# A change to a kernel

A Trainium2 kernel in raw Bass. Each change is traced through the code before it is run; then its result is given, and at the end why.

## The inputs

From the reference program:

~~~python
kernel_name = 'mk_flamingo_gated_d1_seqx_r8_66e871'
~~~

The reference program's inputs, by name, type and shape:

~~~text
x: float32 [8, 256, 128]
ctx_1024: float32 [8, 64, 128]
g_xattn: float32 [1]
g_ffn: float32 [1]
L0_xattn_Wq: float32 [128, 128]
L0_xattn_bq: float32 [128]
L0_xattn_Wk: float32 [128, 128]
L0_xattn_bk: float32 [128]
L0_xattn_Wv: float32 [128, 128]
L0_xattn_bv: float32 [128]
L0_xattn_Wo: float32 [128, 128]
L0_xattn_bo: float32 [128]
L0_ffn_w_router: float32 [128, 8]
L0_ffn_w1: float32 [8, 128, 512]
L0_ffn_b1: float32 [8, 512]
L0_ffn_w2: float32 [8, 512, 128]
L0_ffn_b2: float32 [8, 128]
~~~

## The kernel

This version passes the check below. Parts that the changes do not touch are left out, as marked.

~~~python
import concourse.bass as bass
import numpy as np
from concourse import mybir
from contextlib import ExitStack
F32 = mybir.dt.float32
BF16 = mybir.dt.bfloat16
I32 = mybir.dt.int32
U32 = mybir.dt.uint32
ALU = mybir.AluOpType
ACT = mybir.ActivationFunctionType
AX = mybir.AxisListType
P = 128
B, S, D = 8, 256, 128
N = 64
HEADS = 16
HD = D // HEADS
TOPK = 32
E_N = 8
F = 512
FC = F // P
TILES = B * S // P
PAIRS = HEADS // 2
VW = 2 * HD + 2
SCALE = float(HD) ** -0.5
NEG = -3.0e38
DROP = -float(2 ** 100)
HN = N // 2
HALF = TOPK // 2
# ... lines 29 to 31 left out
CHUNKS = 2
CT = TILES // CHUNKS
UNITS = CT + E_N - 1
RINGS = (4, 6)
PLACES = (range(0, 4), range(4, 10))
TURN_FIRST = 1
WW = 2 * F + FC + D
# ... lines 39 to 46 left out
FIRST_UNITS = 10
TILE_UNITS = 2 * (TILES - FIRST_UNITS)
def build(nc, t):
    ctx = ExitStack()
    with ctx:
        def sb(name, shape, dt=F32):
            return ctx.enter_context(nc.sbuf_tensor(name, shape, dt))
        def ps(name, shape):
            return ctx.enter_context(nc.psum_tensor(name, shape, F32))
# ... lines 56 to 66 left out
        ones_col = sb("ones_col", [P, 1])
        removed_weight = sb("removed_weight", [P, 1])
# ... lines 69 to 78 left out
        bq = sb("bq", [P, 1])
# ... lines 80 to 85 left out
        kb = sb("kb", [P, B, HEADS, N])
        vb = sb("vb", [P, B, PAIRS, VW])
        stats = sb("stats", [P, 2, 6])
        mv = sb("mv", [P, 2, 2])
        rstd = sb("rstd", [P, 2, 3])
        xn = sb("xn", [P, 2, D])
        xn_t = sb("xn_t", [P, 2, P])
        q_t = sb("q_t", [P, 2, P])
        s_sb = sb("s_sb", [P, 2, HEADS, N])
        hi = sb("hi", [P, HEADS, HN])
        pairs = sb("pairs", [P, 2, 2 * HEADS, HN])
        rest = sb("rest", [P, 2 * HEADS, HN])
        ranks = sb("ranks", [P, 2 * HEADS, HALF])
        cross = sb("cross", [P, HEADS, HALF])
        limit = sb("limit", [P, HEADS])
        row_max = sb("row_max", [P, 2, HEADS])
        z_sb = sb("z_sb", [P, 2, PAIRS, P])
        drop = sb("drop", [P, 2, HEADS, N], BF16)
        top_mark = sb("top_mark", [P, 2 * HEADS, HN], BF16)
        count = sb("count", [P, 3])
# ... lines 106 to 110 left out
        p_t = sb("p_t", [P, PAIRS, P])
        rden = sb("rden", [P, HEADS])
        cn = sb("cn", [P, D])
        c_t = sb("c_t", [P, P])
# ... lines 115 to 118 left out
        xn2 = sb("xn2", [P, 2, D])
        xn2_all = sb("xn2_all", [P, TILES, D])
# ... lines 121 to 124 left out
        dl = sb("dl", [P, 8])
        el = sb("el", [P, 8])
        esum = sb("esum", [P, 1])
        share = sb("share", [P, 1])
        share_all = sb("share_all", [P, TILES])
        chosen = sb("chosen", [P, TILES, E_N], BF16)
        before = sb("before", [P, P], BF16)
# ... lines 132 to 140 left out
        slot = sb("slot", [P, CHUNKS, CT], U32)
        past = sb("past", [1, UNITS, E_N])
        expert_f = sb("expert_f", [1, UNITS])
        expert = sb("expert", [1, CHUNKS, UNITS], I32)
        zeros = sb("zeros", [P, D])
        w_ring = sb("w_ring", [P, sum(RINGS), WW])
        xs_ring = sb("xs_ring", [P, sum(RINGS), D])
        xs_t = sb("xs_t", [P, 2, P])
        h_t = sb("h_t", [P, 2, FC, P])
# ... lines 150 to 158 stand in the diff
        ps_total = ps_front[:, 384 + CT * E_N:384 + (CT + 1) * E_N]
        ps_att = ps("ps_att", [P, 512])
        ps_pv = ps_att[:, 0:PAIRS * VW].rearrange("p (j v) -> p j v", v=VW)
        ps_c = ps_x2 = ps_att[:, 144:272]
        ps_o = ps_att[:, 272:400]
        ps_l = ps_att[:, 400:408]
        ps_count = ps_att[0:1, 408:410]
        x_first, x_rest = sem("x_first"), sem("x_rest")
        w_q, w_kv, w_v, w_late, w_moe, consts_in = sem("w_q"), sem("w_kv"), sem("w_v"), sem("w_late"), sem("w_moe"), sem("consts_in")
        consts_set, gate_ready = sem("consts_set"), sem("gate_ready")
        k_mm, k_ready, kb_zero, kb_ready = sem("k_mm"), sem("k_ready"), sem("kb_zero"), sem("kb_ready")
        v_mm, vb_zero, v_ready = sem("v_mm"), sem("vb_zero"), sem("v_ready")
        st1_raw, st1, var1, rsq1, r1 = sem("st1_raw"), sem("st1"), sem("var1"), sem("rsq1"), sem("r1")
        xn_ready, xt_mm, xt_ready, q_mm, q_ready = sem("xn_ready"), sem("xt_mm"), sem("xt_ready"), sem("q_mm"), sem("q_ready")
        s_mm, s_ready = sem("s_mm"), sem("s_ready")
        paired, max_ready, negated = sem("paired"), sem("max_ready"), sem("negated")
        found, marked, penalised, removed = sem("found"), sem("marked"), sem("penalised"), sem("removed")
        crossed, limit_ready, drop_ready, z_ready = sem("crossed"), sem("limit_ready"), sem("drop_ready"), sem("z_ready")
        count_mm, count_read, drop_ok = sem("count_mm"), sem("count_read"), sem("drop_ok")
        drop_id_set, p_mm, pt_ready = sem("drop_id_set"), sem("p_mm"), sem("pt_ready")
        pv_mm, rden_ready, cn_ready, c_mm, ct_ready, o_mm = sem("pv_mm"), sem("rden_ready"), sem("cn_ready"), sem("c_mm"), sem("ct_ready"), sem("o_mm")
        x1_ready = sem("x1_ready")
        st2_raw, st2, var2, rsq2, r2 = sem("st2_raw"), sem("st2"), sem("var2"), sem("rsq2"), sem("r2")
        xn2_kept = sem("xn2_kept")
        xn2_ready, x2_mm, x2_ready, l_mm = sem("xn2_ready"), sem("x2_mm"), sem("x2_ready"), sem("l_mm")
        top_ready, dl_ready, el_ready, idx_ready = sem("top_ready"), sem("dl_ready"), sem("el_ready"), sem("idx_ready")
# ... lines 185 to 190 left out
        xs_mm, xs_ready, h_mm, h_ready, y_mm, y_ready = (sem("xs_mm"), sem("xs_ready"), sem("h_mm"), sem("h_ready"),
                                                        sem("y_mm"), sem("y_ready"))
        out_ready, stored = sem("out_ready"), sem("stored")
        y_out = [sem(f"y_out{ch}") for ch in range(CHUNKS)]
        y_in = [[sem(f"y_in{ch}_{tt}") for tt in range(CT)] for ch in range(CHUNKS)]
        block = ctx.enter_context(nc.Block())
        class Unit:
            def __init__(self, chunk, turn, r, even=0):
                self.chunk, self.slot, self.uses = chunk, PLACES[chunk][r], turn + 1
# ... lines 200 to 205 stand in the diff
            def go(eng):
                def peeled(k):
                    j = 2 * (k - FIRST_UNITS)
                    js = range(j, j + 2) if FIRST_UNITS <= k < TILES else ()
                    step_of(k, k % 2, k, k // 2, [unit(0, j) for j in js])
                k = first
                for a, b in LOOPS:
                    for k in range(k, min(a, last)):
# ... lines 214 to 220 left out
                for k in range(k, last):
                    peeled(k)
            return go
        def units_after(eng, rows, hidden, out):
            first = [unit(0, j) for j in range(TILE_UNITS, UNITS)] + [unit(1, j) for j in range(TURN_FIRST)]
            last = [unit(1, j) for j in range(TURN_FIRST + 2 * RINGS[1], UNITS)]
# ... lines 227 to 244 left out
        def has(k, lag):
            return k is None or 0 <= k - lag < TILES
        def later(k, lag, n):
            return k is None or k - lag >= n
        @block.sync
        def _(sp):
            sp.dma_start(x_all[:, 0:2, :], t["x"][:, 0:2, :]).then_inc(x_first, 16)
            sp.dma_start(const[:], t["const"]).then_inc(consts_in, 16)
            sp.dma_start(wq[:], t["wq"]).then_inc(w_q, 16)
            sp.dma_start(bq[:], t["bq"]).then_inc(w_q, 16)
            sp.wait_ge(k_ready, 1)
            sp.dma_start(x_all[:, 2:TILES, :], t["x"][:, 2:TILES, :]).then_inc(x_rest, 16)
            sp.wait_ge(zeros_set, 1)
            sp.wait_ge(s_ready, 1)
            for ch in range(CHUNKS):
                sp.dma_start(t["xs"][ch].rearrange("(j p) d -> p j d", p=P),
                             zeros[:].unsqueeze(1).to_broadcast([P, UNITS, D])).then_inc(cleared, 16)
# ... lines 262 to 303 left out
            sp.wait_ge(stored, 16 * TILES // 2)
        @block.gpsimd
        def _(pool):
# ... lines 307 to 309 left out
            nc.gpsimd.memset(ones_col[:], 1.0).then_inc(consts_set, 1)
            nc.gpsimd.memset(ones_bf[:], 1.0).then_inc(consts_set, 1)
            nc.gpsimd.memset(lowest[:], NEG).then_inc(consts_set, 1)
            nc.gpsimd.memset(removed_weight[:], DROPPED / REMOVED).then_inc(consts_set, 1)
# ... lines 314 to 321 left out
            def rsqrt(st_sem, var_sem, rsq_sem, r_sem, mv_, r_, n):
                pool.wait_ge(st_sem, n + 1)
                pool.nop(nofuse=True)
                nc.gpsimd.tensor_scalar(r_[:, 2:3], mv_[:, 1:2], EPS, None, ALU.add).then_inc(var_sem, 1)
                pool.wait_ge(var_sem, n + 1)
                nc.gpsimd.tensor_tensor(r_[:, 0:1], r_[:, 2:3], half_neg[:], ALU.pow).then_inc(rsq_sem, 1)
                pool.wait_ge(rsq_sem, n + 1)
                pool.nop(nofuse=True)
                nc.gpsimd.tensor_scalar(r_[:, 1:2], mv_[:, 0:1], r_[:, 0:1], -1.0, ALU.mult, ALU.mult).then_inc(r_sem, 1)
            def spread_keys(b):
                nc.gpsimd.tensor_tensor(kb[:, b, :, :], k_t[:, b, :].unsqueeze(1).to_broadcast([P, HEADS, N]),
                                        head_mask.unsqueeze(2).to_broadcast([P, HEADS, N]),
                                        ALU.mult).then_inc(kb_ready, 1)
            def scatter(ch, tiles):
                pool.wait_ge(cleared, 16 * CHUNKS)
                pool.wait_ge(slot_ready, ch + 1)
                pool.wait_ge(xn2_kept, CT * (ch + 1))
                for tt in tiles:
                    nc.gpsimd.indirect_dma_start(
                        t["xs"][ch], bass.IndirectOffsetOnAxis(slot[:, ch, tt:tt + 1], 0),
                        xn2_all[:, ch * CT + tt, :], None).then_inc(scattered, 16)
            def gather(ch):
                pool.wait_ge(y_out[ch], 16 * UNITS)
                for tt in range(CT):
                    nc.gpsimd.indirect_dma_start(
                        y_back[:, ch, tt, :], None, t["ys"][ch],
                        bass.IndirectOffsetOnAxis(slot[:, ch, tt:tt + 1], 0)).then_inc(y_in[ch][tt], 16)
            def take_out(k, par, side):
                rows = slice(side * HEADS, side * HEADS + HEADS)
                pool.wait_ge(marked, 2 * k + 1 + side)
                pool.nop(nofuse=True)
                nc.gpsimd.tensor_tensor(rest[:, rows, :], top_mark[:, rows, :], lowest[:].unsqueeze(2).to_broadcast([P, HEADS, HN]),
                                        ALU.mult).then_inc(penalised, 1)
                pool.wait_ge(penalised, 2 * k + 1 + side)
                nc.gpsimd.tensor_tensor(rest[:, rows, :], rest[:, rows, :], pairs[:, par, rows, :], ALU.add).then_inc(removed, 1)
            def step(k, par, kk, half, units):
# ... lines 358 to 363 stand in the diff
                        pool.wait_ge(p_mm, k - 1)
                    nc.gpsimd.tensor_tensor(z_sb[:, par].rearrange("p j (h n) -> p (j h) n", h=2), s_sb[:, par],
                                            row_max[:, par].unsqueeze(2).to_broadcast([P, HEADS, N]),
                                            ALU.subtract).then_inc(z_ready, 1)
                if has(kk, 2):
# ... lines 369 to 383 stand in the diff
                    scatter(0, range(CT // 2, CT))
            run(step, -2, TILES + 2)(pool)
            scatter(1, range(CT))
            gather(0)
            gather(1)
        @block.scalar
        def _(act):
# ... lines 391 to 393 left out
            act.dma_start(ctx_twice[:], t["ctx"].unsqueeze(2).to_broadcast([P, B, 2, N])).then_inc(w_v, 16)
# ... lines 395 to 400 left out
            for free_two in (xs_ready, h_ready, y_ready):
                act.sem_inc(free_two, 2)
            def norm(xin, r_, out, r_sem, n, out_sem):
                act.wait_ge(r_sem, n + 1)
                nc.scalar.activation(out, xin, ACT.Identity, scale=r_[:, 0:1], bias=r_[:, 1:2]).then_inc(out_sem, 1)
            def unit_rows(u):
                act.wait_ge(xs_mm, u.n + 1)
                act.wait_ge(h_mm, u.n + 1)
                nc.scalar.activation(xs_t[:, u.par, :], ps_xs, ACT.Copy).then_inc(xs_ready, 1)
            def unit_hidden(u):
# ... lines 411 to 422 stand in the diff
                sel, att, rou = has(kk, 0), has(kk, 1), has(kk, 2)
                u = units or [None, None]
                if u[0]:
                    unit_rows(u[0])
                if rou:
                    if later(kk, 2, 1):
                        act.wait_ge(xn2_kept, k - 2)
                    norm(x1_all[:, bass.ds(k - 2, 1), :], rstd2, xn2[:, par, :], r2, k - 2, xn2_ready)
# ... lines 431 to 441 stand in the diff
                    act.wait_ge(dl_ready, k - 1)
                    nc.scalar.activation(el[:], dl[:], ACT.Exp, accum_out=esum[:]).then_inc(el_ready, 1)
                if u[1]:
                    unit_rows(u[1])
                if att:
                    act.wait_ge(c_mm, k)
                    if later(kk, 1, 1):
                        act.wait_ge(o_mm, k - 1)
# ... lines 450 to 461 stand in the diff
                    norm(x_all[:, bass.ds(k + 2, 1), :], rstd[:, par, :], xn[:, par, :], r1, k + 2, xn_ready)
                if kk == -2:
# ... lines 464 to 490 stand in the diff
                    for hh in range(2):
                        rows = slice(64 * hh, 64 * hh + 64)
                        src = ps_p[rows, :, :].rearrange("p b (j h d) -> p b j h d", h=2, d=HD)[:, :, :, hh, :]
                        nc.scalar.activation(vb[rows, :, :, hh * HD:hh * HD + HD], src, ACT.Copy).then_inc(v_ready, 1)
                    act.wait_ge(w_late, 64)
                    nc.scalar.activation(tg[:], gates[:], ACT.Tanh).then_inc(gate_ready, 1)
            run(step, -2, TILES + 2)(act)
            units_after(act, unit_rows, unit_hidden, unit_out)
        @block.vector
        def _(dve):
            def find(k, par, r, side):
                src = rest[:] if r else pairs[:, par]
                for g in range(side * HEADS, side * HEADS + HEADS):
                    last = nc.vector.max(ranks[:, g, 8 * r:8 * r + 8], src[:, g, :])
                last.then_inc(found, 1)
            def mark(k, par, side):
                rows = slice(side * HEADS, side * HEADS + HEADS)
                dve.wait_ge(found, 4 * k + 1 + side)
                if side == 0 and later(k if type(k) is int else None, 0, 1):
                    dve.wait_ge(count_mm, k)
                nc.vector.scalar_tensor_tensor(top_mark[:, rows, :], pairs[:, par, rows, :], 0.0,
                                               ranks[:, rows, 7:8].to_broadcast([P, HEADS, HN]),
                                               ALU.add, ALU.is_ge, accum_out=count[:, side:side + 1]).then_inc(marked, 1)
# ... lines 514 to 526 left out
            def check_ties(k, par, kk):
                if not has(kk, 1):
                    return
                nxt = (par + 1) % 2
# ... lines 531 to 535 left out
                dve.sem_inc(drop_ok, 1)
            def dispatch(ch):
                p0 = PLANS * ch + 1
                dve.wait_ge(rank_mm, ch + 1)
                nc.vector.tensor_tensor(full[:], ps_total.unsqueeze(2).to_broadcast([P, E_N, CT]),
                                        edges.unsqueeze(1).to_broadcast([P, E_N, CT]), ALU.is_gt).then_inc(plan, 1)
                dve.wait_ge(plan, p0)
                nc.vector.tensor_reduce(n_units[:], full[:], AX.X, ALU.add).then_inc(plan, 1)
                dve.wait_ge(plan, p0 + 1)
                nc.vector.tensor_tensor(upto[:], n_units[:].unsqueeze(1).to_broadcast([P, E_N, E_N]),
                                        upto_mask.rearrange("p (a b) -> p a b", b=E_N), ALU.mult).then_inc(plan, 1)
                dve.wait_ge(plan, p0 + 2)
                nc.vector.tensor_reduce(last_unit[:], upto[:], AX.X, ALU.add).then_inc(plan, 1)
                dve.wait_ge(plan, p0 + 3)
                nc.vector.tensor_tensor(first_unit[:], last_unit[:], n_units[:], ALU.subtract).then_inc(plan, 1)
                dve.wait_ge(plan, p0 + 4)
                nc.vector.scalar_tensor_tensor(place[:], first_unit[:].unsqueeze(1).to_broadcast([P, CT, E_N]), float(P),
                                               ps_rank, ALU.mult, ALU.add).then_inc(plan, 1)
                dve.wait_ge(plan, PLANS * ch + PLACED)
                nc.vector.tensor_tensor(place_own[:], place[:], chosen[:, ch * CT:ch * CT + CT, :], ALU.mult).then_inc(plan, 1)
                dve.wait_ge(plan, p0 + 6)
                nc.vector.tensor_reduce(slot_f[:], place_own[:], AX.X, ALU.add).then_inc(plan, 1)
                nc.vector.tensor_tensor(past[:], last_unit[0:1, :].unsqueeze(1).to_broadcast([1, UNITS, E_N]),
                                        unit_no[0:1, :].unsqueeze(2).to_broadcast([1, UNITS, E_N]), ALU.is_le).then_inc(plan, 1)
                dve.wait_ge(plan, p0 + 7)
                nc.vector.tensor_copy(slot[:, ch, :], slot_f[:]).then_inc(slot_ready, 1)
                dve.wait_ge(plan, p0 + 8)
                nc.vector.tensor_reduce(expert_f[:], past[:], AX.X, ALU.add).then_inc(plan, 1)
                dve.wait_ge(plan, p0 + 9)
                nc.vector.tensor_scalar(expert[:, ch, :], expert_f[:], float(E_N - 1), None, ALU.min).then_inc(expert_ready, 1)
            def combine(ch):
                for tt in range(CT):
                    tile = ch * CT + tt
                    dve.wait_ge(y_in[ch][tt], 16)
                    nc.vector.scalar_tensor_tensor(y_back[:, ch, tt, :], y_back[:, ch, tt, :], share_all[:, tile:tile + 1],
                                                   x1_all[:, tile, :], ALU.mult, ALU.add).then_inc(out_ready, 1)
            def step(k, par, kk, half, units):
                nxt = (par + 1) % 2
                sel, att, rou, fr, nx = has(kk, 0), has(kk, 1), has(kk, 2), has(kk, -2), has(kk, -1)
                if sel:
                    dve.wait_ge(paired, 2 * k + 2)
# ... lines 577 to 579 left out
                if sel:
                    mark(k, par, 0)
                    dve.wait_ge(negated, k + 1)
# ... lines 583 to 590 left out
                if rou:
                    dve.wait_ge(top_ready, k - 1)
                    nc.vector.tensor_scalar(dl[:], top8[:], top8[:, 0:1], None, ALU.subtract).then_inc(dl_ready, 1)
                    nc.vector.max_index(idx8[:], top8[:], ps_l).then_inc(idx_ready, 1)
                if fr:
# ... lines 596 to 599 left out
                    if later(kk, -2, 2):
                        dve.wait_ge(r1, k + 1)
                    nc.vector.bn_stats(stats[:, par, :], x_all[:, bass.ds(k + 2, 1), :].rearrange("p a d -> p (a d)")
                                       ).then_inc(st1_raw, 1)
                if rou:
                    dve.wait_ge(idx_ready, k - 1)
                    nc.vector.tensor_copy(idxf[:], idx8[:, 0:1]).then_inc(idxf_ready, 1)
                if fr:
                    dve.wait_ge(st1_raw, k + 3)
                    dve.nop(nofuse=True)
                    nc.vector.bn_aggr(mv[:, par, :], stats[:, par, :]).then_inc(st1, 1)
                if rou:
                    dve.wait_ge(idxf_ready, k - 1)
                    nc.vector.tensor_scalar(chosen[:, bass.ds(k - 2, 1), :].rearrange("p a e -> p (a e)"), iota8, idxf[:],
                                            None, ALU.is_equal).then_inc(chosen_ready, 1)
                if sel:
                    dve.wait_ge(removed, 2 * k + 1)
                    dve.nop(nofuse=True)
                    find(k, par, 1, 0)
# ... lines 619 to 628 stand in the diff
                                            ).then_inc(share_ready, 1)
                if att:
                    dve.wait_ge(rden_ready, k)
                    nc.vector.tensor_tensor(cn[:].rearrange("p (j h d) -> p j h d", h=2, d=HD),
                                            ps_pv[:, :, 0:2 * HD].rearrange("p j (h d) -> p j h d", h=2),
                                            rden[:].rearrange("p (j h) -> p j h", h=2).unsqueeze(3).to_broadcast([P, PAIRS, 2, HD]),
# ... lines 635 to 651 stand in the diff
                        dve.wait_ge(gate_ready, 1)
                    x1 = x1_all[:, bass.ds(k - 1, 1), :].rearrange("p a d -> p (a d)")
# ... lines 654 to 688 stand in the diff
                    nc.vector.tensor_copy(before[:], const[:, C_BEFORE:C_BEFORE + P]).then_inc(before_set, 1)
            ties = ctx.enter_context(dve.register("ties"))
            run(step, -2, TILES + 2)(dve)
            dve.wait_ge(chosen_ready, TILES)
            dispatch(1)
            dve.wait_ge(share_ready, TILES)
# ... lines 695 to 697 left out
        def _(pe):
            def unit_rows(u, fronts):
                pe.wait_ge(xs_in[u.slot], u.uses * 16)
                pe.wait_ge(xs_ready, u.n + 2)
                pe.wait_ge(q_ready, fronts)
# ... lines 703 to 718 stand in the diff
                nc.tensor.matmul(y, ones_row[:], w_ring[0:1, u.slot, 2 * F + FC:WW], start=False, stop=True).then_inc(y_mm, 1)
            def rank(ch):
                pe.wait_ge(chosen_ready, CT * (ch + 1))
                pe.wait_ge(before_set, 1)
                pe.wait_ge(q_ready, min(CT * (ch + 1) + 3, TILES))
                pe.wait_ge(xs_ready, 2 + ch * TILE_UNITS)
                own = chosen[:, ch * CT:ch * CT + CT, :]
                nc.tensor.matmul(ps_rank, before[:], own, start=True, stop=False)
                for tt in range(CT - 1):
                    left = CT - 1 - tt
                    nc.tensor.matmul(ps_rank[:, tt + 1:CT, :], ones_bf[:],
                                     own[:, tt:tt + 1, :].to_broadcast([P, left, E_N]), start=False, stop=(left == 1))
                for tt in range(CT):
                    last = nc.tensor.matmul(ps_total, ones_bf[:], own[:, tt, :], start=(tt == 0), stop=(tt == CT - 1))
                last.then_inc(rank_mm, 1)
            def step(k, par, kk, half, units):
                nxt = (par + 1) % 2
                att, rou = has(kk, 1), has(kk, 2)
# ... lines 737 to 748 stand in the diff
                    pe.wait_ge(drop_ok, k)
# ... lines 750 to 756 stand in the diff
                                                drop_id[:], start=False, stop=True)
                    last.then_inc(p_mm, 1)
                if u[0]:
                    unit_hidden(u[0])
                if u[1]:
                    unit_rows(u[1], fronts)
                if att:
                    pe.wait_ge(pt_ready, k)
                    if later(kk, 1, 1):
                        pe.wait_ge(idx_ready, k - 1)
                    for j in range(PAIRS):
                        last = nc.tensor.matmul(ps_pv[:, j, :], p_t[:, j, :],
                                                vb[:, bass.ds(att_batch, 1), j, :].rearrange("p a v -> p (a v)"),
                                                start=True, stop=True)
                    last.then_inc(pv_mm, 1)
                if kk == CT + 1:
                    rank(0)
                if u[1]:
                    unit_hidden(u[1])
# ... lines 776 to 793 stand in the diff
                        pe.wait_ge(w_late, 64)
                    nc.tensor.matmul(ps_o, c_t[:], wo[:], start=True, stop=False)
# ... lines 796 to 806 stand in the diff
                        pe.wait_ge(q_ready, k + 2)
                    if units:
                        pe.wait_ge(xs_ready, units[-1].n + 3)
# ... lines 810 to 826 stand in the diff
                    last.then_inc(v_mm, 1)
            pe.sem_inc(h_mm, 2)
            pe.sem_inc(y_mm, 2)
            pe.wait_ge(w_kv, 48)
            nc.tensor.matmul(ps_s[:, 0:8, :], wk[:], ctx_t[:], start=True, stop=True).then_inc(k_mm, 1)
            pe.wait_ge(consts_in, 16)
            run(step, -2, TILES + 2)(pe)
            rank(1)
            pe.wait_ge(plan, PLANS + PLACED)
            units_after(pe, lambda u: unit_rows(u, TILES), unit_hidden, unit_out)
# ... lines 837 to 880 left out
~~~

## The check

Each version is built for the chip and then run in the instruction-level simulator with its race detector on. The run must end, and the outputs must be finite and agree with the reference within bounds. A version can fail by a data race, a semaphore race, a deadlock, NaN or inf, wrong values, a read of memory that it has not written, or a refusal by the build. The simulator fills memory that was never written with NaN and refuses most reads of bytes that still belong to an earlier tile.

## Change 1, to the kernel above

~~~diff
--- before.py
+++ after.py
@@ -150,9 +150,9 @@
         y_all = sb("y_all", [P, 2 * UNITS, D])
         y_back = x_all[:].rearrange("p (c t) d -> p c t d", c=CHUNKS)
         ps_s = ps("ps_s", [P, HEADS, N])
-        ps_p = ps_s[:].rearrange("p (j h) n -> p j (h n)", h=2)
-        ps_h = [ps(f"ps_h{i}", [P, FC, P]) for i in range(2)]
-        ps_y = [ps(f"ps_y{i}", [P, 512])[:, 0:D] for i in range(2)]
+        ps_p = ps("ps_p", [P, PAIRS, P])
+        ps_h = [ps("ps_h", [P, FC, P]), ps_s[:, 0:HEADS // 2, :].rearrange("p (c q) n -> p c (q n)", c=FC)]
+        ps_y = [ps("ps_y", [P, 512])[:, 0:D], ps_p[:, 0, :]]
         ps_front = ps("ps_front", [P, 512])
         ps_xt, ps_q, ps_xs = ps_front[:, 0:128], ps_front[:, 128:256], ps_front[:, 256:384]
         ps_rank = ps_front[:, 384:384 + CT * E_N].rearrange("p (t e) -> p t e", e=E_N)
@@ -200,6 +200,8 @@
                 self.j = turn * RINGS[chunk] + r
                 self.n = self.j + chunk * UNITS
                 self.par = even if type(turn) is not int else self.n % 2
+                beside_tiles = chunk == 0 and (type(turn) is not int or self.n < TILE_UNITS)
+                self.bank, self.back = (0, 1) if beside_tiles else (self.par, 2)
         def unit(chunk, j):
             return Unit(chunk, j // RINGS[chunk], j % RINGS[chunk])
         def run(step_of, first, last):
@@ -358,6 +360,15 @@
                 if has(kk, 0):
                     take_out(k, par, 0)
                     take_out(k, par, 1)
+                if kk == CT + 1:
+                    scatter(0, range(CT // 2))
+                if has(kk, -2):
+                    rsqrt(st1, var1, rsq1, r1, mv[:, par, :], rstd[:, par, :], k + 2)
+                if kk is not None:
+                    if kk == -2:
+                        pool.wait_ge(k_ready, 1)
+                    for b in range(2 * kk + 3, min(2 * kk + 5, B)) if kk > -2 else (0,):
+                        spread_keys(b)
                 if has(kk, 0):
                     pool.wait_ge(max_ready, k + 1)
                     if later(kk, 0, 2):
@@ -369,15 +380,6 @@
                     pool.wait_ge(xn2_ready, k - 1)
                     nc.gpsimd.tensor_copy(xn2_all[:, bass.ds(k - 2, 1), :].rearrange("p a d -> p (a d)"), xn2[:, par, :]
                                           ).then_inc(xn2_kept, 1)
-                if kk == CT + 1:
-                    scatter(0, range(CT // 2))
-                if has(kk, -2):
-                    rsqrt(st1, var1, rsq1, r1, mv[:, par, :], rstd[:, par, :], k + 2)
-                if kk is not None:
-                    if kk == -2:
-                        pool.wait_ge(k_ready, 1)
-                    for b in range(2 * kk + 3, min(2 * kk + 5, B)) if kk > -2 else (0,):
-                        spread_keys(b)
                 if has(kk, 1):
                     rsqrt(st2, var2, rsq2, r2, mv2[:], rstd2[:], k - 1)
                 if kk == CT + 1:
@@ -411,12 +413,12 @@
                 act.wait_ge(h_mm, u.n + 3)
                 act.wait_ge(y_mm, u.n + 1)
                 for c in range(FC):
-                    last = nc.scalar.activation(h_t[:, u.par, c, :], ps_h[u.par][:, c, :], ACT.Relu,
+                    last = nc.scalar.activation(h_t[:, u.par, c, :], ps_h[u.bank][:, c, :], ACT.Relu,
                                                 bias=w_ring[:, u.slot, 2 * F + c:2 * F + c + 1])
                 last.then_inc(h_ready, 1)
             def unit_out(u):
                 act.wait_ge(y_mm, u.n + 3)
-                nc.scalar.activation(y_all[:, bass.ds(u.n, 1), :].rearrange("p a d -> p (a d)"), ps_y[u.par], ACT.Copy
+                nc.scalar.activation(y_all[:, bass.ds(u.n, 1), :].rearrange("p a d -> p (a d)"), ps_y[u.bank], ACT.Copy
                                      ).then_inc(y_ready, 1)
             def step(k, par, kk, half, units):
                 nxt = (par + 1) % 2
@@ -431,11 +433,17 @@
                 if rou:
                     act.wait_ge(x2_mm, k - 1)
                     nc.scalar.activation(xn2_t[:], ps_x2, ACT.Copy).then_inc(x2_ready, 1)
+                if has(kk, -1):
+                    act.wait_ge(s_mm, k + 2)
+                    if later(kk, -1, 2):
+                        act.wait_ge(z_ready, k)
+                        act.wait_ge(drop_ok, k)
+                    nc.scalar.activation(s_sb[:, nxt], ps_s[:], ACT.Copy).then_inc(s_ready, 1)
                 if att:
                     act.wait_ge(p_mm, k)
                     if later(kk, 1, 1):
                         act.wait_ge(pv_mm, k - 1)
-                    nc.scalar.activation(p_t[:], ps_p, ACT.Exp, scale=SCALE).then_inc(pt_ready, 1)
+                    nc.scalar.activation(p_t[:], ps_p[:], ACT.Exp, scale=SCALE).then_inc(pt_ready, 1)
                 if u[0]:
                     unit_hidden(u[0])
                 if rou:
@@ -450,12 +458,6 @@
                     nc.scalar.activation(c_t[:], ps_c, ACT.Copy).then_inc(ct_ready, 1)
                 if u[1]:
                     unit_hidden(u[1])
-                if has(kk, -1):
-                    act.wait_ge(s_mm, k + 2)
-                    if later(kk, -1, 2):
-                        act.wait_ge(z_ready, k)
-                        act.wait_ge(drop_ok, k)
-                    nc.scalar.activation(s_sb[:, nxt], ps_s[:], ACT.Copy).then_inc(s_ready, 1)
                 if u[0]:
                     unit_out(u[0])
                 if has(kk, -2):
@@ -464,27 +466,27 @@
                     act.wait_ge(w_kv, 48)
                     act.wait_ge(k_mm, 1)
                     nc.scalar.activation(k_t[:], ps_s[:, 0:8, :], ACT.Identity, bias=bk[:]).then_inc(k_ready, 1)
+                if has(kk, -2):
+                    act.wait_ge(xt_mm, k + 3)
+                    nc.scalar.activation(xn_t[:, par, :], ps_xt, ACT.Copy).then_inc(xt_ready, 1)
+                if has(kk, -2):
+                    if kk == -2:
+                        act.wait_ge(w_q, 32)
+                    act.wait_ge(q_mm, k + 3)
+                    nc.scalar.activation(q_t[:, par, :], ps_q, ACT.Identity, bias=bq[:]).then_inc(q_ready, 1)
+                if has(kk, -1):
+                    act.wait_ge(paired, 2 * k + 3)
+                    if later(kk, -1, 2):
+                        act.wait_ge(removed, 2 * k)
+                    nc.scalar.activation(pairs[:, nxt, HEADS:2 * HEADS, :], hi[:], ACT.Copy, scale=-1.0).then_inc(negated, 1)
                 if sel:
                     act.wait_ge(count_mm, k + 1)
                     if later(kk, 0, 1):
                         act.wait_ge(drop_ok, k)
                     nc.scalar.activation(count_sq[:], ps_count, ACT.Square, bias=less_dropped[:], accum_out=count_off[:]
                                          ).then_inc(count_read, 1)
-                if has(kk, -2):
-                    act.wait_ge(xt_mm, k + 3)
-                    nc.scalar.activation(xn_t[:, par, :], ps_xt, ACT.Copy).then_inc(xt_ready, 1)
-                if has(kk, -1):
-                    act.wait_ge(paired, 2 * k + 3)
-                    if later(kk, -1, 2):
-                        act.wait_ge(removed, 2 * k)
-                    nc.scalar.activation(pairs[:, nxt, HEADS:2 * HEADS, :], hi[:], ACT.Copy, scale=-1.0).then_inc(negated, 1)
                 if u[1]:
                     unit_out(u[1])
-                if has(kk, -2):
-                    if kk == -2:
-                        act.wait_ge(w_q, 32)
-                    act.wait_ge(q_mm, k + 3)
-                    nc.scalar.activation(q_t[:, par, :], ps_q, ACT.Identity, bias=bq[:]).then_inc(q_ready, 1)
                 if kk == -1:
                     act.wait_ge(v_mm, 1)
                     act.wait_ge(vb_zero, 3)
@@ -619,10 +621,29 @@
                 if rou:
                     dve.wait_ge(el_ready, k - 1)
                     nc.vector.reciprocal(share[:], esum[:]).then_inc(share_a, 1)
+                if sel:
+                    dve.wait_ge(removed, 2 * k + 2)
+                    dve.nop(nofuse=True)
+                    find(k, par, 1, 1)
+                if nx:
+                    low, high = s_sb[:, nxt, :, 0:HN], s_sb[:, nxt, :, HN:N]
+                    dve.wait_ge(s_ready, k + 2)
+                    if later(kk, -1, 1):
+                        dve.wait_ge(negated, k + 1)
+                    nc.vector.tensor_tensor(hi[:], low, high, ALU.max).then_inc(paired, 1)
+                if sel:
+                    dve.wait_ge(found, 4 * k + 4)
+                    nc.vector.scalar_tensor_tensor(cross[:], ranks[:, HEADS:2 * HEADS, :], -1.0, ranks[:, 0:HEADS, :],
+                                                   ALU.mult, ALU.min).then_inc(crossed, 1)
+                if nx:
+                    nc.vector.tensor_tensor(pairs[:, nxt, 0:HEADS, :], low, high, ALU.min).then_inc(paired, 1)
                 if att:
                     dve.wait_ge(pv_mm, k)
                     den = ps_pv[:, :, 2 * HD:VW]
                     nc.vector.reciprocal(rden[:].rearrange("p (j h) -> p j h", h=2), den).then_inc(rden_ready, 1)
+                if sel:
+                    dve.wait_ge(crossed, k + 1)
+                    nc.vector.tensor_reduce(limit[:], cross[:], AX.X, ALU.max).then_inc(limit_ready, 1)
                 if rou:
                     dve.wait_ge(share_a, k - 1)
                     nc.vector.tensor_scalar(share_all[:, bass.ds(k - 2, 1)], share[:], tg[:, 1:2], None, ALU.mult
@@ -635,17 +656,18 @@
                                             ALU.mult).then_inc(cn_ready, 1)
                 if kk == CT + 1:
                     dispatch(0)
+                if nx:
+                    dve.wait_ge(paired, 2 * k + 3)
+                    if later(kk, -1, 2):
+                        dve.wait_ge(z_ready, k)
+                    nc.vector.tensor_reduce(row_max[:, nxt], hi[:], AX.X, ALU.max).then_inc(max_ready, 1)
                 if sel:
-                    dve.wait_ge(removed, 2 * k + 2)
-                    dve.nop(nofuse=True)
-                    find(k, par, 1, 1)
-                if sel:
-                    dve.wait_ge(found, 4 * k + 4)
-                    nc.vector.scalar_tensor_tensor(cross[:], ranks[:, HEADS:2 * HEADS, :], -1.0, ranks[:, 0:HEADS, :],
-                                                   ALU.mult, ALU.min).then_inc(crossed, 1)
-                if sel:
-                    dve.wait_ge(crossed, k + 1)
-                    nc.vector.tensor_reduce(limit[:], cross[:], AX.X, ALU.max).then_inc(limit_ready, 1)
+                    dve.wait_ge(limit_ready, k + 1)
+                    if later(kk, 0, 2):
+                        dve.wait_ge(p_mm, k - 1)
+                    nc.vector.scalar_tensor_tensor(drop[:, par], s_sb[:, par], 0.0,
+                                                   limit[:].unsqueeze(2).to_broadcast([P, HEADS, N]),
+                                                   ALU.add, ALU.is_le, accum_out=count[:, 2:3]).then_inc(drop_ready, 1)
                 if att:
                     dve.wait_ge(o_mm, k)
                     if kk == 1:
@@ -654,35 +676,16 @@
                     nc.vector.scalar_tensor_tensor(x1, ps_o, tg[:, 0:1],
                                                    x_all[:, bass.ds(k - 1, 1), :].rearrange("p a d -> p (a d)"),
                                                    ALU.mult, ALU.add).then_inc(x1_ready, 1)
-                if sel:
-                    dve.wait_ge(limit_ready, k + 1)
-                    if later(kk, 0, 2):
-                        dve.wait_ge(p_mm, k - 1)
-                    nc.vector.scalar_tensor_tensor(drop[:, par], s_sb[:, par], 0.0,
-                                                   limit[:].unsqueeze(2).to_broadcast([P, HEADS, N]),
-                                                   ALU.add, ALU.is_le, accum_out=count[:, 2:3]).then_inc(drop_ready, 1)
                 if att:
                     dve.wait_ge(x1_ready, k)
                     dve.nop(nofuse=True)
                     nc.vector.bn_stats(stats2[:], x1).then_inc(st2_raw, 1)
-                if nx:
-                    low, high = s_sb[:, nxt, :, 0:HN], s_sb[:, nxt, :, HN:N]
-                    dve.wait_ge(s_ready, k + 2)
-                    if later(kk, -1, 1):
-                        dve.wait_ge(negated, k + 1)
-                    nc.vector.tensor_tensor(hi[:], low, high, ALU.max).then_inc(paired, 1)
                 if att:
                     dve.wait_ge(st2_raw, k)
                     if later(kk, 1, 1):
                         dve.wait_ge(r2, k - 1)
                     dve.nop(nofuse=True)
                     nc.vector.bn_aggr(mv2[:], stats2[:]).then_inc(st2, 1)
-                if nx:
-                    nc.vector.tensor_tensor(pairs[:, nxt, 0:HEADS, :], low, high, ALU.min).then_inc(paired, 1)
-                    dve.wait_ge(paired, 2 * k + 3)
-                    if later(kk, -1, 2):
-                        dve.wait_ge(z_ready, k)
-                    nc.vector.tensor_reduce(row_max[:, nxt], hi[:], AX.X, ALU.max).then_inc(max_ready, 1)
                 if kk == -1:
                     dve.wait_ge(consts_in, 16)
                     nc.vector.tensor_scalar(drop_id[:], ident, DROP, None, ALU.mult).then_inc(drop_id_set, 1)
@@ -703,16 +706,16 @@
                 nc.tensor.transpose(ps_xs, xs_ring[:, u.slot, :], ident).then_inc(xs_mm, 1)
             def unit_hidden(u):
                 pe.wait_ge(w_in[u.slot], u.uses * 16)
-                pe.wait_ge(h_ready, u.n + 1)
+                pe.wait_ge(h_ready, u.n + 3 - u.back)
                 pe.wait_ge(xs_ready, u.n + 3)
                 for c in range(FC):
-                    last = nc.tensor.matmul(ps_h[u.par][:, c, :], w_ring[:, u.slot, c * P:c * P + P],
+                    last = nc.tensor.matmul(ps_h[u.bank][:, c, :], w_ring[:, u.slot, c * P:c * P + P],
                                             xs_t[:, u.par, :], start=True, stop=True)
                 last.then_inc(h_mm, 1)
             def unit_out(u):
-                pe.wait_ge(y_ready, u.n + 1)
+                pe.wait_ge(y_ready, u.n + 3 - u.back)
                 pe.wait_ge(h_ready, u.n + 3)
-                y = ps_y[u.par]
+                y = ps_y[u.bank]
                 for c in range(FC):
                     nc.tensor.matmul(y, h_t[:, u.par, c, :], w_ring[:, u.slot, F + c * D:F + c * D + D],
                                      start=(c == 0), stop=False)
@@ -737,12 +740,28 @@
                 att_batch, next_batch = (half - 1 + par, half + par) if kk is None else ((kk - 1) // 2, (kk + 1) // 2)
                 fronts = k + 2 if kk is None else min(kk + 2, TILES)
                 u = units or [None, None]
+                def scores(hh):
+                    heads = slice(8 * hh, 8 * hh + 8)
+                    mm = nc.tensor.matmul(ps_s[:, heads, :], q_t[:, nxt, :],
+                                          kb[:, bass.ds(next_batch, 1), heads, :].rearrange("p a h n -> p (a h n)"),
+                                          start=True, stop=True)
+                    if hh == 1:
+                        mm.then_inc(s_mm, 1)
                 if u[0]:
                     unit_rows(u[0], fronts)
+                if has(kk, -1):
+                    pe.wait_ge(q_ready, k + 2)
+                    pe.wait_ge(kb_ready, B if kk is None else next_batch + 1)
+                    if later(kk, -1, 1):
+                        pe.wait_ge(s_ready, k + 1)
+                    scores(0)
                 if rou:
                     pe.wait_ge(xn2_ready, k - 1)
                     pe.wait_ge(count_read, k if kk is None or kk <= TILES else TILES)
                     nc.tensor.transpose(ps_x2, xn2[:, par, :], ident).then_inc(x2_mm, 1)
+                if has(kk, -1):
+                    scores(1)
+                if rou:
                     pe.wait_ge(x2_ready, k - 1)
                     nc.tensor.matmul(ps_l, xn2_t[:], wr[:], start=True, stop=True).then_inc(l_mm, 1)
                 if att:
@@ -750,7 +769,10 @@
                     pe.wait_ge(z_ready, k)
                     if kk == 1:
                         pe.wait_ge(drop_id_set, 1)
-                    pe.wait_ge(s_ready, (k + 1) if kk is None or kk < TILES else TILES)
+                    if kk == 1:
+                        pe.wait_ge(v_ready, 2)
+                    if later(kk, 1, 1):
+                        pe.wait_ge(pt_ready, k - 1)
                     for j in range(PAIRS):
                         nc.tensor.matmul(ps_p[:, j, :], z_sb[:, nxt, j, :], ident, start=True, stop=False, is_transpose=True)
                         last = nc.tensor.matmul(ps_p[:, j, :], drop[:, nxt, 2 * j:2 * j + 2, :].rearrange("p h n -> p (h n)"),
@@ -776,18 +798,6 @@
                 if att:
                     pe.wait_ge(cn_ready, k)
                     nc.tensor.transpose(ps_c, cn[:], ident).then_inc(c_mm, 1)
-                if has(kk, -1):
-                    pe.wait_ge(q_ready, k + 2)
-                    pe.wait_ge(kb_ready, B if kk is None else next_batch + 1)
-                    if kk == 0:
-                        pe.wait_ge(v_ready, 2)
-                    if not att and later(kk, -1, 1):
-                        pe.wait_ge(s_ready, k + 1)
-                    for hh in range(2):
-                        last = nc.tensor.matmul(ps_s[:, 8 * hh:8 * hh + 8, :], q_t[:, nxt, :],
-                                                kb[:, bass.ds(next_batch, 1), 8 * hh:8 * hh + 8, :].rearrange("p a h n -> p (a h n)"),
-                                                start=True, stop=True)
-                    last.then_inc(s_mm, 1)
                 if att:
                     pe.wait_ge(ct_ready, k)
                     if kk == 1:
@@ -796,11 +806,6 @@
                     nc.tensor.matmul(ps_o, ones_row[:], bo_row[:], start=False, stop=True).then_inc(o_mm, 1)
                 if u[0]:
                     unit_out(u[0])
-                if has(kk, 0):
-                    pe.wait_ge(drop_ready, k + 1)
-                    nc.tensor.matmul(ps_count[:, 0:1], count[:, 2:3], ones_col[:], start=True, stop=True)
-                    nc.tensor.matmul(ps_count[:, 1:2], count[:, 0:1], removed_weight[:], start=True, stop=False)
-                    nc.tensor.matmul(ps_count[:, 1:2], count[:, 1:2], removed_weight[:], start=False, stop=True).then_inc(count_mm, 1)
                 if has(kk, -2):
                     pe.wait_ge(xn_ready, k + 3)
                     if later(kk, -2, 1):
@@ -810,17 +815,23 @@
                     if kk == CT + 1:
                         pe.wait_ge(plan, PLACED)
                     nc.tensor.transpose(ps_xt, xn[:, par, :], ident).then_inc(xt_mm, 1)
-                if u[1]:
-                    unit_out(u[1])
                 if has(kk, -2):
                     pe.wait_ge(xt_ready, k + 3)
                     if kk == -2:
                         pe.wait_ge(w_q, 32)
                     nc.tensor.matmul(ps_q, wq[:], xn_t[:, par, :], start=True, stop=True).then_inc(q_mm, 1)
+                if has(kk, 0):
+                    pe.wait_ge(drop_ready, k + 1)
+                    if att:
+                        pe.wait_ge(x1_ready, k)
+                    nc.tensor.matmul(ps_count[:, 0:1], count[:, 2:3], ones_col[:], start=True, stop=True)
+                    nc.tensor.matmul(ps_count[:, 1:2], count[:, 0:1], removed_weight[:], start=True, stop=False)
+                    nc.tensor.matmul(ps_count[:, 1:2], count[:, 1:2], removed_weight[:], start=False, stop=True).then_inc(count_mm, 1)
+                if u[1]:
+                    unit_out(u[1])
                 if kk == -1:
                     pe.wait_ge(w_v, 48)
                     pe.wait_ge(consts_set, 7)
-                    pe.wait_ge(s_ready, 1)
                     for b in range(B):
                         nc.tensor.matmul(ps_p[:, b, :], ctx_twice[:, b].rearrange("p a n -> p (a n)"), wv[:], start=True, stop=False)
                         last = nc.tensor.matmul(ps_p[:, b, :], ones_row[:], bv_row[:], start=False, stop=True)
~~~

### Trace

1. The hunks in order.
   - PSUM: `ps_p` becomes its own `[P, PAIRS, P]` tensor. `ps_h[1]` is a view of `ps_s[:, 0:8, :]` and `ps_y[1]` is `ps_p[:, 0, :]`.
   - Unit: adds `bank` and `back`.
   - Pool step: `scatter(0, range(CT // 2))`, `rsqrt(st1, ...)` and `spread_keys` move above the `z_sb` subtract and above the `xn2_all` copy.
   - ACT: units index `u.bank`. The `s_sb` copy moves before `p_t`. `q_t` and the negation move before `count_sq`.
   - DVE: `find(k, par, 1, 1)`, `hi`, `cross`, `pairs`, `limit`, `row_max` and `drop` are interleaved and moved earlier, with `drop` before `x1`.
   - PE: unit waits use `u.back`. Scores split in two and move to the front. The P matmuls wait on `pt_ready` and `v_ready`. The count matmuls come after `ps_q` with a new `x1_ready` wait.

2. Constants: `TILES` = 8*256/128 = 16, `CT` = 8, `UNITS` = 15, `TILE_UNITS` = 2*(16-10) = 12, `PAIRS` = 8. PSUM per partition: `ps_s` 16*64*4 = 4096 bytes (2 banks), `ps_p` 8*128*4 = 4096 (2), `ps_h` 2048 (1), `ps_y` 2048 (1), `ps_front` 1, `ps_att` 1. That is 8 banks, exactly what the Trainium skill's PSUM page gives. `ps_h[1]` is `p (c q) n` with c=4, q=2, so [P, 4, 128] inside one bank. Space and shapes close.

3. Do units that share bank 0 overwrite each other? `h_ready` starts at 2, so unit n's read brings it to n+3. With `back` = 1, PE waits for n+2, which is unit n-1's read. At the hand-over, unit 12 has `bank` 0 and `back` 2, so it waits only for 13, unit 10's read, while unit 11 also used bank 0. PE has already passed `pe.wait_ge(h_ready, u.n + 3)` = 14 in `unit_out(11)`. For `ps_y[0]`, `unit_out(12)` waits `h_ready` 15. That increment comes from an ACT instruction placed after ACT's `unit_out(11)`, and the PSUM page calls the ScalarE queue strict FIFO. Closed.

4. Unit 13 is the first to write `ps_s` and `ps_p`. The last `ps_s` read is tile 15's `s_sb` copy at step 14, before ACT's `unit_hidden(11)` at step 15, whose `h_ready` PE has waited for. The last `ps_p` read is tile 15's Exp at step 16, covered by `pe.wait_ge(pt_ready, k)` at that step. Closed.

5. Scores: `scores(0)` for tile k+1 waits `s_ready` k+1, tile k's copy. At kk = -1 that wait is skipped. The old contents were read by the `k_t` activation, whose `k_ready` precedes `kb_ready`, which PE waits on. The ACT copy waits `s_mm` k+2, incremented only by `scores(1)`. PE puts `ps_x2` between the halves, and ACT serves `xn2_ready` before asking for `s_mm`, so there is no cycle. `x2_ready` is also served before the copy. Closed.

6. P matmuls: at kk = 1 they wait `v_ready` 2, both reads of the V product in `ps_p`. From k = 2 they wait `pt_ready` k-1. The removed `pe.wait_ge(s_ready, 1)` before the V matmuls protected `ps_s`, which they no longer touch. Closed.

7. Count matmuls: `ps_count` lies in `ps_att`, as does `ps_o`. With `drop` now ahead of `x1` on DVE, `drop_ready` no longer covers the read of `ps_o`, but `pe.wait_ge(x1_ready, k)` was added. The next `ps_x2` write waits `count_read` k. At kk = 1 there is no `ps_x2`, but `drop_ok` 1 is waited for before `ps_pv` is written. Closed.

8. DVE: `hi` is overwritten after `negated` k+1. `pairs[:, nxt]` was last read by the Pool for tile k-1, and `removed` 2k+2 is already past. `row_max[:, nxt]` is behind `z_ready` k. `drop[:, par]` is behind `p_mm` k-1. `s_sb[:, nxt]` is rewritten only after `z_ready` k and `drop_ok` k. Closed.

9. Pool step, new order: `take_out` twice, `if kk == CT + 1: scatter(0, range(CT // 2))`, `rsqrt`, `spread_keys`, `z_sb`, then under `has(kk, 2)` the copy ending in `.then_inc(xn2_kept, 1)`. The `scatter` body contains `pool.wait_ge(xn2_kept, CT * (ch + 1))`, which is 8 for ch = 0. How many increments precede it at kk = 9?
   - `has(kk, 2)` first holds at kk = 2: tile 0, `xn2_kept` 1.
   - kk = 5: tile 3, value 4.
   - kk = 8: tile 6, value 7.
   - kk = 9: tile 7, value 8, but its copy now stands below the scatter.

   The Pool therefore reaches the wait at value 7.

10. Could something else supply the eighth increment? The copy into `xn2_all` is the only printed producer. ACT's wait `act.wait_ge(xn2_kept, k - 2)` before it overwrites an `xn2` half fits one increment per tile. `scatter(1, ...)` waits for 16, which equals the 16 tiles exactly. The left-out Pool lines before the loop cannot be checked, but these counts match no initial credit. The old order put the copy before the scatter and reached 8 at kk = 9 with no slack.

11. Is the scatter's other condition, `slot_ready` 1, reachable? DVE reaches `dispatch(0)` at kk = 9 after `removed` 20, which both `take_out` calls supply, and `s_ready` 11. That needs `z_ready` 9 from step 8, and PE's `rank(0)` needs `chosen_ready` 8 from earlier in DVE's step. So that wait can be met, and the block is the `xn2_kept` wait alone. The Pool sequencer cannot pass its own wait to issue the copy behind it. `rsqrt(st1...)` for tile 11 and `z_sb` for tile 9 never issue either. ACT then blocks on `r1` 12, and PE on `xn_ready` 12.

12. Remaining moves: `rsqrt` needs `st1` k+3, which DVE issues before waiting on `removed`. `spread_keys` needs only `k_ready`. ACT's negation needs `paired` 2k+3, supplied before DVE waits on `o_mm`. None blocks earlier than step 9.

13. Weighing: the PSUM sharing and the reordered DVE, ACT and PE work all close on printed waits. The moved first-half scatter waits for a value that its own queue produces only later, on every schedule, at step 9. The forecast is that the run stops there with the Pool engine waiting on `xn2_kept` 8 while it holds 7.

Verdict before the run: it deadlocks (chance of passing: 3 in 100).

### Result

The version deadlocked.

~~~text
DeadlockException: Deadlock detected!
simulate(): machine quiescent with 8 timeline(s) still parked — deadlock:
  Core 0: PL waits for an instruction of its own.
  The program has branches, so an instruction said to be still to come may never run.
  Core 0: PL is stuck at I-947 (RegisterMove, just before kernel.py:342): xn2_kept (Sem158) is 7 and must be >= 8. PL I-970 (TensorCopy, kernel.py:381) would add 1, but comes 15 instructions after this wait, on the same engine; 6 more instructions would add to it.
  Core 0: ACT is stuck at I-1524 (Activation, kernel.py:407): r1 (Sem121) is 11 and must be >= 12. PL I-965 (TensorScalarPtr, kernel.py:332) would add 1, but comes 12 instructions after I-947, where PL is stuck; 2 more instructions would add to it.
  Core 0: SP is stuck at I-92 (DMACopy, kernel.py:270): scattered (Sem175) is 0 and must be >= 128. PL I-948 (DMACopy, kernel.py:342) would add 16, but comes 1 instruction after I-947, where PL is stuck; 15 more instructions would add to it.
  Core 0: DVE is stuck at I-3531 (EventSemaphore, just before kernel.py:535): count_read (Sem141) is 9 and must be >= 10. ACT I-1534 (Activation, kernel.py:486) would add 1, but comes 6 instructions after I-1524, where ACT is stuck; 4 more instructions would add to it.
  Core 0: PE is stuck at I-5027 (EventSemaphore, just before kernel.py:817): xn_ready (Sem122) is 11 and must be >= 12. ACT I-1524 (Activation, kernel.py:407) would add 1, but ACT is stuck at it; 2 more instructions would
~~~

## Trying a fix

Step 9 found it: PL is parked in `scatter(0, range(CT // 2))` with `xn2_kept` 7 against 8, and the named I-970 TensorCopy is the moved-below copy, 15 instructions later. ACT's `r1` 11 and PE's `xn_ready` 11 follow. The scatter must come after that copy.

~~~diff
--- before.py
+++ after.py
@@ -361,6 +361,4 @@
                     take_out(k, par, 0)
                     take_out(k, par, 1)
-                if kk == CT + 1:
-                    scatter(0, range(CT // 2))
                 if has(kk, -2):
                     rsqrt(st1, var1, rsq1, r1, mv[:, par, :], rstd[:, par, :], k + 2)
@@ -381,4 +379,6 @@
                     nc.gpsimd.tensor_copy(xn2_all[:, bass.ds(k - 2, 1), :].rearrange("p a d -> p (a d)"), xn2[:, par, :]
                                           ).then_inc(xn2_kept, 1)
+                if kk == CT + 1:
+                    scatter(0, range(CT // 2))
                 if has(kk, 1):
                     rsqrt(st2, var2, rsq2, r2, mv2[:], rstd2[:], k - 1)
~~~

At kk = 9 the copy now issues first and supplies `xn2_kept` 8. The Pool may still wait there for `slot_ready` 1, but `rsqrt(st1, ...)` and `z_sb` are already issued, and `dispatch(0)` needs nothing behind the scatter. `rsqrt(st2, ...)` follows it, as before the change. The main risk is a race in the shared PSUM views after step 9, which the stopped run never reached; their printed waits close. Chance of passing: 88 in 100.

The patched version passed the check.

The patched version passed the check, which confirms the new place of the scatter and that no second fault stops this run; it was not run on a chip. The patch cures the fault: the wait keeps its value and its producer now comes first. It gives up only the early place of the first-half scatter; `rsqrt(st1, ...)` and `spread_keys` stay ahead of `z_sb`. The other hunks passed together, and none was tested alone.

## Why change 1 failed

The rule comes from the code and the message: an in-order engine cannot pass its own wait to reach the increment behind it. Before change 1 the copy into `xn2_all` stood above the scatter, so the eighth increment came first. A chip would hang too: the Trainium skill's page on debugging hangs lists an unsatisfiable semaphore wait as a cause (not run).

The trace in hindsight. The forecast of the trace was right. Step 9 decided it and step 10 confirmed the single printed producer. The message confirms step 11: the stop is at `xn2_kept`, after the scatter's `cleared` and `slot_ready` waits. Step 10 left open an initial credit in left-out Pool lines; the value 7 settles that there is none. The end of step 3 leans on `units_after`, whose body is mostly left out. The stopped run did not test the bank sharing and reordering of steps 2 to 8 beyond the trip kk = 9, in which ACT and PE stopped. The patched version keeps them and passed, which bears those steps out together, though not hunk by hunk.

To carry over. When a block containing a semaphore wait moves earlier in an engine's program, count the increments that can still arrive at the trip where the block runs: those that the same engine issues before the new position, and those that other engines can issue without anything behind the wait. If the sum is below the value waited for, the engine stops there. The same count is due when a producer moves below a wait of its own engine.
